# A change to a kernel

A Trainium2 kernel in raw Bass. Each change is traced through the code before it is run; then its result is given, and at the end why.

## The inputs

From the reference program:

~~~python
kernel_name = 'mk_sandwich_d2_jaxref_r8_be8f3e'
~~~

The reference program's inputs, by name, type and shape:

~~~text
L0_attn_x: float32 [4, 1024, 128]
L0_attn_Wqkv: float32 [384, 128]
L0_attn_Wout: float32 [128, 128]
L0_ffn_w_ln1: float32 [128]
L0_ffn_Wq: float32 [128, 1024]
L0_ffn_Wkva: float32 [128, 48]
L0_ffn_Wkvb: float32 [16, 512]
L0_ffn_Wo: float32 [1024, 128]
L0_ffn_w_ln2: float32 [128]
L0_ffn_Wgate: float32 [128, 8]
L0_ffn_expert_bias: float32 [8]
L0_ffn_Wg: float32 [8, 128, 64]
L0_ffn_Wu: float32 [8, 128, 64]
L0_ffn_Wd: float32 [8, 64, 128]
L0_ffn_sWg: float32 [1, 128, 64]
L0_ffn_sWu: float32 [1, 128, 64]
L0_ffn_sWd: float32 [1, 64, 128]
L1_attn_w_qkv: float32 [128, 384]
L1_ffn_U1: float32 [128, 32]
L1_ffn_V1: float32 [32, 512]
L1_ffn_b1: float32 [512]
L1_ffn_U2: float32 [512, 32]
L1_ffn_V2: float32 [32, 128]
L1_ffn_b2: float32 [128]
~~~

## The kernel

This version passes the check below. Parts that the changes do not touch are left out, as marked.

~~~python
from contextlib import ExitStack
import concourse.bass as bass
from concourse import mybir
import numpy as np
P = 128
F32 = mybir.dt.float32
BF16 = mybir.dt.bfloat16
ALU = mybir.AluOpType
ACT = mybir.ActivationFunctionType
AX_X = mybir.AxisListType.X
BATCH, T, C = 4, 1024, 128
TOK = BATCH * T
TILES = TOK // P
CH = 512
CT = CH // P
HALVES = T // CH
KB = T // P
HEADS, QUAD = 16, 4
NQ = HEADS // QUAD
ITEMS = BATCH * NQ
# ... lines 21 to 23 left out
VW = 32
EPS = 1e-5
BASE = 1
# ... lines 27 to 29 left out
LAT, ROPE, MD = 16, 32, 48
# ... lines 31 to 66 left out
def build(nc, ins, consts, out):
    stack = ExitStack()
    with stack:
# ... lines 70 to 72 left out
        def sem(name):
            phase_sems.append(nc.alloc_semaphore(name=name))
            nc.sync.sem_inc(phase_sems[-1], BASE)
# ... lines 76 to 95 left out
        o_d = scratch("o_d", [ITEMS, P, T])
        xx_d = scratch("xx_d", [TOK, C])
        x_res = sb("x_res", [P, TILES, C])
        identity = sb("identity", [P, P])
# ... lines 100 to 107 left out
        wout_m = sb("wout_m", [P, 2, C])
        ps = stack.enter_context(nc.psum_tensor("ps", [P, 8, UNIT], F32))
# ... lines 110 to 118 left out
        NB = 4
        q_buf = sb("q_buf", [P, NB, 3 * QUAD * T], BF16)
# ... lines 121 to 145 left out
        with nc.Block() as block:
# ... lines 147 to 153 left out
            def _(pool):
# ... lines 155 to 160 left out
                nc.gpsimd.tensor_copy(ident_bf[:, :], identity[:, :]).then_inc(c_const, 1)
# ... lines 162 to 191 left out
        def tiles_of(res, b, u):
            return res[:, bass.ds((b * HALVES + u) * CT, CT), :]
        class Norm:
# ... lines 195 to 204 left out
            def stats(self, dve, b, u, src):
                dve.wait_ge(self.s_ve, 2 * b + BASE)
                for t in range(CT):
                    i = nc.vector.bn_stats(self.bn[:, u, t, :], src[:, t, :])
                i.then_inc(self.s_bn, 1)
                wait_alone(dve, self.s_bn, 2 * b + u + 1)
                for t in range(CT):
                    i = nc.vector.bn_aggr(self.mv[:, u, t, :], self.bn[:, u, t, :])
                i.then_inc(self.s_mv, 1)
            def inverse(self, pool, b, u):
                wait_alone(pool, self.s_mv, 2 * b + u + 1, (self.s_out, 2 * b))
                nc.gpsimd.tensor_scalar(self.ve[:, u, :], self.mv[:, u, :, 1], EPS, None, ALU.add).then_inc(self.s_ve, 1)
# ... lines 217 to 225 left out
        class RootMean:
# ... lines 227 to 244 left out
            def inverse(self, pool, b, u):
                wait_alone(pool, self.s_ms, 2 * b + u + 1, (self.s_out, 2 * b))
                nc.gpsimd.tensor_scalar(self.ve[:, u, :], self.ms[:, u, :], EPS, None, ALU.add).then_inc(self.s_ve, 1)
# ... lines 248 to 259 left out
        def run_chunks(eng, body, front=(), rest=None):
            for step in front:
                step(0, 0)
            with eng.Fori(0, BATCH - 1) as b:
                body(b, 0, (b, 1))
                body(b, 1, (b + 1, 0))
                if rest is not None:
                    rest(b)
            body(BATCH - 1, 0, (BATCH - 1, 1))
            body(BATCH - 1, 1, None)
            if rest is not None:
                rest(BATCH - 1)
        def project_heads8(name, wq, wk, wv):
            area_at[0] = 0
            norm = Norm(name + "ln")
# ... lines 275 to 280 left out
            s_T = sem(name + "_T")
# ... lines 282 to 290 left out
            with nc.Block() as block:
                @block.vector
                def _(dve):
# ... lines 294 to 296 left out
                    with dve.Fori(0, BATCH) as b:
                        for u in range(2):
                            norm.stats(dve, b, u, tiles_of(x_res, b, u))
                        for u in range(2):
                            dve.wait_ge(s_T, 2 * b + BASE)
# ... lines 302 to 324 left out
                def _(pe):
                    with pe.Fori(0, BATCH) as b:
                        for u in range(2):
                            pe.wait_ge(norm.s_out, 2 * b + u + 1 + BASE)
                            pe.wait_ge(s_xT, 2 * b + BASE)
                            transpose_chunk(u, xn[:, u, :, :]).then_inc(s_T, 1)
# ... lines 331 to 342 left out
                def _(act):
                    with act.Fori(0, BATCH) as b:
                        for u in range(2):
                            act.wait_ge(s_T, 2 * b + u + 1 + BASE)
                            act.wait_ge(s_v, 2 * b + BASE)
                            nc.scalar.activation(xnT[:, u, :], ps[:, u, :], ACT.Copy).then_inc(s_xT, 1)
# ... lines 349 to 359 left out
                def _(sp):
# ... lines 361 to 374 left out
                    for u in range(2):
                        sp.wait_ge(s_st[u], 16 * 7 * BATCH + BASE)
        def attention(name, scale, latent, has_max, clip):
# ... lines 378 to 389 left out
            s_ld = [sem(f"{nm}_ld{s}") for s in range(NB)]
# ... lines 391 to 411 left out
            def clear(eng, slots, done):
                for s in slots:
                    eng.memset(q_buf[:, s, 0:6 * T].bitcast(F32), 0.0).then_inc(done, 1)
# ... lines 415 to 445 left out
            with nc.Block() as block:
                @block.sync
                def _(sp):
                    def load(b, i, off):
                        s = slot(i, off)
                        n = b * NQ + i + off
                        if latent:
                            for c in range(3):
                                for hf in range(2):
                                    t = 2 * c + hf
                                    sp.dma_start(qs[48 * hf:48 * hf + MD, s, c, :, :],
                                                 qm_d[bass.ds(n, 1), QTERM[t], :, :, :]
                                                 .rearrange("n r h t -> (n r) h t")).then_inc(s_ld[s], 16)
                            seq = b + (i + off) // NQ
                            for c in range(3):
                                sp.dma_start(ks[0:2 * MD, s, c, :],
                                             kterm_d[c][bass.ds(seq, 1), :, :]
                                             .rearrange("n r t -> (n r) t")).then_inc(s_ld[s], 16)
                            sp.dma_start(vs[:, s, :, :],
                                         vm_d[bass.ds(seq * T, T), :].rearrange("(k p) w -> p k w", p=P))\
                                .then_inc(s_ld[s], 16)
                        else:
                            seq = b + (i + off) // NQ
                            quad = (i + off) % NQ
                            for pr in range(2):
                                for t in range(6):
                                    sp.dma_start(qs[64 * pr + 8 * t:64 * pr + 8 * t + 8, s, 0, pr:QUAD:2, :],
                                                 q8_d[bass.ds(n, 1), pr, QTERM[t], :, :, :]
                                                 .rearrange("n d h t -> (n d) h t")).then_inc(s_ld[s], 16)
                                for t0, cnt in ((0, 3), (3, 2), (5, 1)):
                                    sp.dma_start(
                                        qs[64 * pr + 8 * t0:64 * pr + 8 * (t0 + cnt), s, 1, 0:2, :],
                                        k8_d[bass.ds(n, 1), pr, 0:cnt, :, :, :]
                                        .rearrange("n c d h t -> (n c d) h t")).then_inc(s_ld[s], 16)
                            if has_max:
                                for pr in range(2):
                                    sp.dma_start(qs[64 * pr + 48:64 * pr + 51, s, 0, pr:QUAD:2, :],
                                                 qs[51:54, s, 0, pr:QUAD:2, :])\
                                        .then_inc(s_ld[s], 16)
                            sp.dma_start(vs[:, s, :, :],
                                         v8_d[bass.ds(seq * T, T), quad * QUAD * VW:(quad + 1) * QUAD * VW]
                                         .rearrange("(k p) w -> p k w", p=P)).then_inc(s_ld[s], 16)
# ... lines 488 to 506 left out
                    def take_off_rows(half):
                        for s in (2 * half, 2 * half + 1):
                            for pr in range(2):
                                sp.dma_start(qs[64 * pr + 48:64 * pr + 51, s, 1, 0:2, :],
                                             minus_one.rearrange("p (a t) -> p a t", a=2))\
                                    .then_inc(s_oneld[half], 16)
# ... lines 513 to 542 left out
                def _(pe):
# ... lines 544 to 560 left out
                    def max_unit(m, b, i, off, k):
# ... lines 562 to 564 left out
                        if k == 0:
                            pe.wait_ge(s_ld[s], 16 * n_loads * uses(b, i, off) + BASE)
# ... lines 567 to 605 left out
                    def first():
                        pe.sem_inc(s_pv, PRING)
# ... lines 608 to 618 left out
                    def item(b, i, last):
# ... lines 620 to 623 left out
                        pe.wait_ge(s_ld[s], 16 * n_loads * uses(b, i) + BASE)
# ... lines 625 to 635 left out
                def _(act):
# ... lines 637 to 646 left out
                    run_items(act, item, lambda: act.sem_inc(s_e, S_BANKS))
# ... lines 648 to 667 left out
                def _(dve):
# ... lines 669 to 703 left out
                    def first():
                        if not latent:
                            clear(dve, (0, 1), s_clear[0])
                        if has_max:
                            dve.sem_inc(s_mr, M_BANKS)
# ... lines 709 to 739 left out
        def finish_heads8(name, wo):
            area_at[0] = 0
            norm = Norm(name + "ln")
            oT = work(2, NQ, CH)
            rden = work(2, CT, HEADS)
            on = work(2, CT, C)
            onT = work(2, CH)
            y = work(2, CT, C)
            s_ld = [sem(f"{name}_ld{u}") for u in range(2)]
            s_T = sem(name + "_T")
            s_rd = sem(name + "_rd")
            s_on = sem(name + "_on")
            s_T2 = sem(name + "_T2")
            s_c2 = sem(name + "_c2")
            s_y = sem(name + "_y")
# ... lines 755 to 757 left out
            with nc.Block() as block:
                @block.sync
                def _(sp):
                    def load(b, u, ahead):
                        sp.wait_ge(s_T, 8 * b + 4 * u + 1 + BASE)
                        sp.dma_start(oT[:, u, :, :],
                                     o_d[bass.ds(b * NQ, NQ), :, u * CH:(u + 1) * CH]
                                     .rearrange("n p t -> p n t")).then_inc(s_ld[u], 16)
                    run_chunks(sp, load)
                @block.tensor
                def _(pe):
                    pe.sem_inc(s_T, CT + 1)
                    if wo is not None:
                        pe.sem_inc(s_T2, 2)
                    def turn_outputs(b, u):
                        pe.wait_ge(s_ld[u], 16 * (b + 1) + BASE)
                        for t in range(CT):
                            pe.wait_ge(s_on, 8 * b + 4 * u + t + 1 + BASE)
                            for q in range(NQ):
                                i = nc.tensor.transpose(ps[:, banks[t], q * P:(q + 1) * P],
                                                        oT[:, u, q, t * P:(t + 1) * P], identity[:, :])
                            i.then_inc(s_T, 1)
                    def body(b, u, ahead):
                        if wo is not None:
                            pe.wait_ge(s_on, 8 * b + 4 * u + 4 + CT + BASE)
                            pe.wait_ge(s_c2, 2 * b + BASE)
                            transpose_chunk(2 + u, on[:, u, :, :]).then_inc(s_T2, 1)
                        if ahead is not None:
                            turn_outputs(*ahead)
                        if wo is not None:
                            pe.wait_ge(s_c2, 2 * b + u + 1 + BASE)
                            pe.wait_ge(s_yc, 2 * b + BASE)
                            for t in range(CT):
                                i = nc.tensor.matmul(ps[:, 4 + u, t * P:(t + 1) * P],
                                                     onT[:, u, t * P:(t + 1) * P], wo, start=True, stop=True)
                            i.then_inc(s_y, 1)
                    run_chunks(pe, body, (turn_outputs,))
                @block.scalar
                def _(act):
                    def body(b, u, ahead):
                        act.wait_ge(s_T2, 2 * b + u + 3 + BASE)
                        act.wait_ge(s_y, 2 * b + BASE)
                        nc.scalar.activation(onT[:, u, :], ps[:, 2 + u, :], ACT.Copy).then_inc(s_c2, 1)
                        act.wait_ge(s_y, 2 * b + u + 1 + BASE)
                        act.wait_ge(s_res, 2 * b + u + 1 + BASE)
                        nc.scalar.activation(y[:, u, :, :].rearrange("p a b -> p (a b)"), ps[:, 4 + u, :],
                                             ACT.Copy).then_inc(s_yc, 1)
                    if wo is not None:
                        run_chunks(act, body)
                @block.gpsimd
                def _(pool):
                    run_chunks(pool, lambda b, u, ahead: norm.inverse(pool, b, u))
                @block.vector
                def _(dve):
                    dve.sem_inc(s_on, CT)
                    dve.sem_inc(s_res, 2)
                    def normalise(b, u):
                        if wo is not None:
                            dve.wait_ge(s_T2, 2 * b + u + 1 + BASE)
                        for t in range(CT):
                            dve.wait_ge(s_T, 8 * b + 4 * u + t + 2 + CT + BASE)
                            o3 = ps[:, banks[t], :].rearrange("p (h w) -> p h w", w=VW)
                            nc.vector.reciprocal(rden[:, u, t, :], o3[:, :, 8]).then_inc(s_rd, 1)
                        for t in range(CT):
                            dve.wait_ge(s_rd, 8 * b + 4 * u + t + 1 + BASE)
                            o3 = ps[:, banks[t], :].rearrange("p (h w) -> p h w", w=VW)
                            nc.vector.tensor_tensor(
                                on[:, u, t, :].rearrange("p (h d) -> p h d", d=8), o3[:, :, 0:8],
                                rden[:, u, t, :].unsqueeze(2).to_broadcast([P, HEADS, 8]), ALU.mult)\
                                .then_inc(s_on, 1)
                    def body(b, u, ahead):
                        if ahead is not None:
                            normalise(*ahead)
                        if wo is not None:
# ... lines 832 to 844 stand in the diff
            norm = Norm(name + "ln")
            rms = RootMean(name + "rm")
            xr = work(2, CT, C)
            xrT = work(2, CH)
            JOBS = 7
            t_cos = work(2, CH)
            t_sin = work(2, CH)
            val = work(JOBS, CH)
            rest = work(JOBS, CH)
            parts = work(JOBS, 3, CH, dt=BF16)
            v_pad = work(2, CT, VW)
            xx = work(2, CT, C)
            table = {n: work(T, parts=consts[n].shape[0]) for n in TABLES}
            s_tab = sem(name + "_tab")
            s_xst = [sem(f"{name}_xst{u}") for u in range(2)]
            s_pad = sem(name + "_pad")
            s_T = sem(name + "_T")
            s_xT = sem(name + "_xT")
            s_v = sem(name + "_v")
            s_vp = sem(name + "_vp")
            s_vst = [sem(f"{name}_vst{u}") for u in range(2)]
            s_mm = sem(name + "_mm")
            s_cs = sem(name + "_cs")
            s_val = sem(name + "_val")
            s_p1 = sem(name + "_p1")
            s_r1 = sem(name + "_r1")
            s_p2 = sem(name + "_p2")
            s_p3 = sem(name + "_p3")
            s_st = [sem(f"{name}_st{j}") for j in range(JOBS)]
            tab = {True: ("cos_k", "sin_k"), False: ("cos_q", "sin_q")}
            def job(b, u, j):
                return b * 2 * JOBS + u * JOBS + j, (u * JOBS + j) % 2, (MD if j == 6 else P), j not in (4, 5)
            def stores(j):
                return 6 if j == JOBS - 1 else 3
# ... lines 879 to 881 left out
            def step_ahead(j, ahead, at):
                if ahead is not None and j in at:
                    at[j](*ahead)
            with nc.Block() as block:
                @block.vector
                def _(dve):
                    nc.vector.memset(v_pad, 0.0).then_inc(s_pad, 1)
                    dve.wait_ge(s_pad, 1 + BASE)
                    nc.vector.memset(v_pad[:, :, :, LAT:LAT + 1], 1.0).then_inc(s_pad, 1)
                    dve.sem_inc(s_cs, 2)
                    dve.wait_ge(s_tab, 16 * len(TABLES) + BASE)
                    def statistics(b, u):
                        norm.stats(dve, b, u, tiles_of(x_res, b, u))
                    def apply(b, u):
                        dve.wait_ge(rms.s_out, 2 * b + BASE)
                        dve.wait_ge(s_xst[u], 16 * b + BASE)
                        norm.apply(dve, b, u, tiles_of(x_res, b, u), xx[:, u, :, :])
# ... lines 899 to 903 left out
                    def jobs(b, u, ahead):
                        dve.wait_ge(s_v, 2 * b + u + 1 + BASE)
                        dve.wait_ge(s_vst[u], 16 * b + BASE)
                        nc.vector.tensor_copy(v_pad[:, u, :, 0:LAT],
                                              ps[:, 2 + u, 0:CT * LAT].rearrange("p (t r) -> p t r", t=CT))\
                            .then_inc(s_vp, 1)
                        for j in range(JOBS):
                            n, r, rows, rot = job(b, u, j)
                            dve.wait_ge(s_mm, n + 1 + JOBS + BASE)
                            if rot:
                                dve.wait_ge(s_val, n + BASE)
                                cs, sn = tab[j == 6]
                                nc.vector.tensor_tensor(t_cos[0:rows, r, :], ps[0:rows, 4 + 2 * r, :],
                                                        table[cs][:, u * CH:(u + 1) * CH], ALU.mult)
                                nc.vector.tensor_tensor(t_sin[0:rows, r, :], ps[0:rows, 5 + 2 * r, :],
                                                        table[sn][:, u * CH:(u + 1) * CH], ALU.mult)\
# ... lines 920 to 924 left out
                            if old is not None:
                                third_part(b, *old)
                            step_ahead(j, ahead, {0: statistics, 1: apply})
# ... lines 928 to 930 left out
                    run_chunks(dve, jobs, (statistics, apply), drain)
                @block.gpsimd
                def _(pool):
                    pool.sem_inc(rms.s_go, 1)
                    pool.sem_inc(s_val, 1)
                    pool.sem_inc(s_r1, JOBS)
# ... lines 937 to 942 left out
                    def jobs(b, u, ahead):
                        for j in range(JOBS):
                            n, r, rows, rot = job(b, u, j)
                            if rot:
                                wait_alone(pool, s_cs, n + 1 + 2, (s_r1, n + 1))
                                nc.gpsimd.tensor_tensor(val[0:rows, j, :], t_cos[0:rows, r, :],
                                                        t_sin[0:rows, r, :], ALU.add).then_inc(s_val, 1)
                            else:
                                pool.wait_ge(s_cs, n + 1 + 2 + BASE)
                                pool.wait_ge(s_val, n + 1 + BASE)
                                pool.sem_inc(s_val, 1)
# ... lines 954 to 962 left out
                def _(pe):
                    pe.sem_inc(s_mm, JOBS)
                    def turn(b, u):
                        pe.wait_ge(rms.s_out, 2 * b + u + 1 + BASE)
                        pe.wait_ge(s_xT, 2 * b + BASE)
                        transpose_chunk(u, xr[:, u, :, :]).then_inc(s_T, 1)
                    def jobs(b, u, ahead):
# ... lines 970 to 976 left out
                        for j in range(JOBS):
# ... lines 978 to 990 left out
                            step_ahead(j, ahead, {5: turn})
                    run_chunks(pe, jobs, (turn,))
                @block.scalar
                def _(act):
                    def squares(b, u):
                        act.wait_ge(norm.s_out, 2 * b + u + 1 + BASE)
                        rms.squares(act, b, u, xx[:, u, :, :])
                    def apply(b, u):
                        rms.apply(act, b, u, xx[:, u, :, :], xr[:, u, :, :], (s_T, 2 * b))
                    def copy_turned(b, u):
                        act.wait_ge(s_T, 2 * b + u + 1 + BASE)
                        act.wait_ge(s_mm, JOBS * (2 * b + u) + BASE)
                        nc.scalar.activation(xrT[:, u, :], ps[:, u, :], ACT.Copy, scale=w_sb["ln1"][:, 0:1])\
                            .then_inc(s_xT, 1)
                    def second_part(b, u, j):
                        n, r, rows, rot = job(b, u, j)
                        act.wait_ge(s_r1, n + 1 + JOBS + BASE)
                        nc.scalar.activation(parts[0:rows, j, 1, :], rest[0:rows, j, :], ACT.Copy)\
                            .then_inc(s_p2, 1)
                    def jobs(b, u, ahead):
                        for j in range(JOBS):
# ... lines 1012 to 1014 left out
                            nc.scalar.activation(parts[0:rows, j, 0, :], val[0:rows, j, :], ACT.Copy)\
                                .then_inc(s_p1, 1)
                            old = behind(u, j, 1)
                            if old is not None:
                                second_part(b, *old)
                            step_ahead(j, ahead, {1: squares, 3: apply, 5: copy_turned})
                    run_chunks(act, jobs, (squares, apply, copy_turned), lambda b: second_part(b, 1, JOBS - 1))
                @block.sync
                def _(sp):
                    sp.wait_ge(s_pad, 2 + BASE)
                    sp.sem_inc(s_p3, JOBS)
                    for n in TABLES:
                        sp.dma_start(table[n], consts[n]).then_inc(s_tab, 16)
                    def store_xx(b, u):
                        sp.wait_ge(norm.s_out, 2 * b + u + 1 + BASE)
                        sp.dma_start(xx_d[bass.ds(b * T + u * CH, CH), :].rearrange("(t p) c -> p t c", p=P),
                                     xx[:, u, :, :]).then_inc(s_xst[u], 16)
                    def jobs(b, u, ahead):
                        sp.wait_ge(s_vp, 2 * b + u + 1 + BASE)
                        sp.dma_start(vm_d[bass.ds(b * T + u * CH, CH), :].rearrange("(t p) w -> p t w", p=P),
                                     v_pad[:, u, :, :]).then_inc(s_vst[u], 16)
                        tok = slice(u * CH, (u + 1) * CH)
                        for j in range(JOBS):
                            n, r, rows, rot = job(b, u, j)
                            wait_alone(sp, s_p3, n + 1 + JOBS)
                            if j < 4:
                                for part in range(3):
                                    sp.dma_start(qm_d[bass.ds(b * NQ + j, 1), part, LAT:MD, :, tok]
                                                 .rearrange("n r h t -> (n r h) t"),
                                                 parts[:, j, part, :]).then_inc(s_st[j], 16)
                            elif j < 6:
                                for part in range(3):
                                    sp.dma_start(qm_d[bass.ds(b * NQ + 2 * (j - 4), 2), part, 0:LAT, :, tok]
                                                 .rearrange("n r h t -> n (r h) t"),
                                                 parts[:, j, part, :]).then_inc(s_st[j], 16)
                            else:
                                for t in range(6):
                                    sp.dma_start(kterm_d[t // 2][bass.ds(b, 1), (t % 2) * MD:(t % 2 + 1) * MD, tok]
                                                 .rearrange("n r t -> (n r) t"),
                                                 parts[0:MD, j, KTERM[t], :]).then_inc(s_st[j], 16)
                            step_ahead(j, ahead, {0: store_xx})
                    run_chunks(sp, jobs, (store_xx,))
                    for u in range(2):
                        sp.wait_ge(s_vst[u], 16 * BATCH + BASE)
                        sp.wait_ge(s_xst[u], 16 * BATCH + BASE)
                    for j in range(JOBS):
                        sp.wait_ge(s_st[j], 16 * stores(j) * 2 * BATCH + BASE)
        x2_res = v_buf[:, :, :].rearrange("p a b -> p (a b)").rearrange("p (t c) -> p t c", c=C)
        def finish_latent():
            name = "fl"
            area_at[0] = 0
            oT = work(2, NQ, CH)
            rden = work(2, CT, HEADS)
            on = work(2, CT, 2 * P)
            onT = work(2, 2, CH)
            xx = work(2, CT, C)
            s_xx = [sem(f"{name}_xx{u}") for u in range(2)]
            s_ld = [sem(f"{name}_ld{u}") for u in range(2)]
            s_T = sem(name + "_T")
            s_rd = sem(name + "_rd")
            s_on = sem(name + "_on")
            s_T2 = sem(name + "_T2")
            s_c2 = sem(name + "_c2")
            s_y = sem(name + "_y")
            s_x2 = sem(name + "_x2")
# ... lines 1080 to 1153 stand in the diff
            norm = Norm(name + "ln")
            rms = RootMean(name + "rm")
            GP = PAIRS + 1
            xr = work(2, CT, C)
            xrT = work(2, CH)
            prob = work(2, CT, EXPERTS)
            red = work(2, CT)
            cmp1 = work(2, CT, EXPERTS, EXPERTS)
            cmp2 = work(2, CT, EXPERTS, EXPERTS)
            rank = work(2, CT, EXPERTS)
            comb = work(2, CT, EXPERTS)
            combT = work(2, CH)
            silu = work(2, CH)
            hT = work(2, GP, CH)
            ffn = work(2, CT, C)
            s_T = sem(name + "_T")
            s_xT = sem(name + "_xT")
            s_lg = sem(name + "_lg")
            s_g = sem(name + "_g")
            s_gs = sem(name + "_gs")
            s_ex = sem(name + "_ex")
            s_cT = sem(name + "_cT")
            s_cc = sem(name + "_cc")
            s_gu = sem(name + "_gu")
            s_cb = sem(name + "_cb")
            s_si = sem(name + "_si")
            s_h = sem(name + "_h")
            s_hc = sem(name + "_hc")
            s_z = sem(name + "_z")
            s_ff = sem(name + "_ff")
            s_res = sem(name + "_res")
            GATE = 12
            with nc.Block() as block:
                @block.scalar
                def _(act):
                    with act.Fori(0, BATCH) as b:
                        for u in range(2):
                            rms.squares(act, b, u, tiles_of(x2_res, b, u))
                        for u in range(2):
                            rms.apply(act, b, u, tiles_of(x2_res, b, u), xr[:, u, :, :], (s_T, 2 * b))
                        for u in range(2):
                            act.wait_ge(s_T, 2 * b + u + 1 + BASE)
                            act.wait_ge(s_gu, 2 * GP * b + BASE)
                            nc.scalar.activation(xrT[:, u, :], ps[:, 0, :], ACT.Copy, scale=w_sb["ln2"][:, 0:1])\
# ... lines 1198 to 1201 left out
                        for u in range(2):
                            act.wait_ge(s_cT, 2 * b + u + 1 + BASE)
                            nc.scalar.activation(combT[0:EXPERTS, u, :], ps[0:EXPERTS, 1, :], ACT.Copy)\
# ... lines 1205 to 1214 left out
                def _(pool):
                    pool.sem_inc(rms.s_go, 1)
                    with pool.Fori(0, BATCH) as b:
                        for u in range(2):
                            rms.inverse(pool, b, u)
                        for u in range(2):
                            norm.inverse(pool, b, u)
                @block.tensor
                def _(pe):
                    with pe.Fori(0, BATCH) as b:
                        for u in range(2):
                            pe.wait_ge(rms.s_out, 2 * b + u + 1 + BASE)
                            pe.wait_ge(s_xT, 2 * b + u + BASE)
                            transpose_chunk(0, xr[:, u, :, :]).then_inc(s_T, 1)
# ... lines 1229 to 1236 left out
                        for u in range(2):
                            pe.wait_ge(s_g, GATE * (2 * b + u + 1) + BASE)
                            pe.wait_ge(s_cc, 2 * b + u + BASE)
                            for t in range(CT):
                                i = nc.tensor.transpose(ps[0:EXPERTS, 1, t * P:(t + 1) * P], comb[:, u, t, :],
                                                        identity[:, :])
# ... lines 1243 to 1269 left out
                def _(dve):
                    dve.sem_inc(s_h, 2)
                    def gate(b, u):
# ... lines 1273 to 1305 left out
                        nc.vector.tensor_reduce(red[:, u, :], comb[:, u, :, :], AX_X, ALU.add).then_inc(s_gs, 1)
                        dve.wait_ge(s_gs, 2 * (2 * b + u) + 1 + BASE)
                        nc.vector.reciprocal(red[:, u, :], red[:, u, :]).then_inc(s_gs, 1)
# ... lines 1309 to 1312 left out
                    with dve.Fori(0, BATCH) as b:
# ... lines 1314 to 1316 left out
                        for u in range(2):
                            dve.wait_ge(s_z, 2 * b + BASE)
                            for j in range(GP):
# ... lines 1320 to 1323 left out
                                nc.vector.tensor_tensor(hT[0:rows, u, j, :], ps[0:rows, 4 + r, :],
                                                        silu[0:rows, r, :], ALU.mult).then_inc(s_h, 1)
# ... lines 1326 to 1330 left out
                        for u in range(2):
                            dve.wait_ge(s_z, 2 * b + u + 1 + BASE)
                            dve.wait_ge(s_res, 2 * b + BASE)
                            nc.vector.tensor_tensor(ffn[:, u, :, :],
                                                    ps[:, 6 + u, :].rearrange("p (t c) -> p t c", c=C),
                                                    tiles_of(x2_res, b, u), ALU.add).then_inc(s_ff, 1)
                            dve.wait_ge(s_ff, 2 * b + u + 1 + BASE)
                            norm.stats(dve, b, u, ffn[:, u, :, :])
                        for u in range(2):
                            norm.apply(dve, b, u, ffn[:, u, :, :], ffn[:, u, :, :])
                            dve.wait_ge(norm.s_out, 2 * b + u + 1 + BASE)
                            nc.vector.tensor_tensor(tiles_of(x_res, b, u), tiles_of(x_res, b, u), ffn[:, u, :, :],
                                                    ALU.add).then_inc(s_res, 1)
        def low_rank_ffn():
            name = "lf"
            area_at[0] = 0
            norm = Norm(name + "a")
# ... lines 1348 to 1356 left out
            s_T = sem(name + "_T")
# ... lines 1358 to 1360 left out
            s_y = sem(name + "_y")
# ... lines 1362 to 1366 left out
            with nc.Block() as block:
                @block.vector
                def _(dve):
                    dve.sem_inc(s_yb, 2)
# ... lines 1371 to 1373 left out
                    def front(b, u):
                        norm.stats(dve, b, u, tiles_of(x_res, b, u))
                        dve.wait_ge(s_T, 2 * b + BASE)
                        norm.apply(dve, b, u, tiles_of(x_res, b, u), xn[:, u, :, :])
                    def body(b, u, ahead):
                        if not isinstance(b, int):
                            front(b + 1, u)
                        dve.wait_ge(s_y, 2 * b + u + 3 + BASE)
                        dve.wait_ge(s_res, 2 * b + BASE)
                        nc.vector.tensor_tensor(y[:, u, :, :],
                                                ps[:, y_bank0 + u, :].rearrange("p (t c) -> p t c", c=C),
                                                w_sb["b2"][:, :].unsqueeze(1).to_broadcast([P, CT, C]), ALU.add)\
                            .then_inc(s_yb, 1)
                        dve.wait_ge(s_yb, 2 * b + u + 3 + BASE)
                        norm2.stats(dve, b, u, y[:, u, :, :])
                        norm2.apply(dve, b, u, y[:, u, :, :], y[:, u, :, :])
                        dve.wait_ge(norm2.s_out, 2 * b + u + 1 + BASE)
                        nc.vector.tensor_tensor(tiles_of(x_res, b, u), tiles_of(x_res, b, u), y[:, u, :, :],
                                                ALU.add).then_inc(s_res, 1)
                    run_chunks(dve, body, (front, lambda b, u: front(0, 1)))
                @block.gpsimd
                def _(pool):
                    def body(b, u, ahead):
                        if not isinstance(b, int):
                            norm.inverse(pool, b + 1, u)
                        norm2.inverse(pool, b, u)
# ... lines 1400 to 1402 left out
                def _(pe):
                    pe.sem_inc(s_h, FB + 1)
                    pe.sem_inc(s_y, 2)
# ... lines 1406 to 1410 left out
                    def turn(b, u):
                        pe.wait_ge(norm.s_out, 2 * b + u + 1 + BASE)
                        pe.wait_ge(s_xT, 2 * b + BASE)
                        transpose_chunk(u, xn[:, u, :, :]).then_inc(s_T, 1)
                    def body(b, u, ahead):
                        pe.wait_ge(s_xT, 2 * b + u + 1 + BASE)
                        for f in range(FB):
                            pe.wait_ge(s_gl, FB * (2 * b + u) + f + 1 + BASE)
                            nc.tensor.matmul(ps[:, h_bank0 + f, :], w1[:, f * P:(f + 1) * P], xnT[:, u, :],
                                             start=True, stop=True).then_inc(s_h, 1)
                        if ahead is not None:
                            turn(*ahead)
                        pe.wait_ge(s_yb, 2 * b + u + 1 + BASE)
                        pe.wait_ge(s_gl, FB * (2 * b + u + 2) + BASE)
                        for t in range(CT):
                            for f in range(FB):
                                i = nc.tensor.matmul(ps[:, y_bank0 + u, t * P:(t + 1) * P],
                                                     hT[:, u, f, t * P:(t + 1) * P], w2[:, f, :],
                                                     start=(f == 0), stop=(f == FB - 1))
                        i.then_inc(s_y, 1)
# ... lines 1431 to 1433 left out
                def _(act):
                    act.sem_inc(s_gl, FB)
                    def copy_turned(b, u):
                        act.wait_ge(s_T, 2 * b + u + 1 + BASE)
                        act.wait_ge(s_h, FB * (2 * b + u) + 1 + BASE)
                        nc.scalar.activation(xnT[:, u, :], ps[:, u, :], ACT.Copy).then_inc(s_xT, 1)
                    def body(b, u, ahead):
                        act.wait_ge(s_y, 2 * b + u + 1 + BASE)
                        for f in range(FB):
                            act.wait_ge(s_h, FB * (2 * b + u + 1) + f + 2 + BASE)
                            nc.scalar.activation(hT[:, u, f, :], ps[:, h_bank0 + f, :], ACT.Gelu_apprx_tanh,
                                                 bias=w_sb["b1"][:, f:f + 1]).then_inc(s_gl, 1)
                        if ahead is not None:
                            copy_turned(*ahead)
                    run_chunks(act, body, (copy_turned,))
                @block.sync
                def _(sp):
                    def body(b, u, ahead):
                        sp.wait_ge(s_res, 2 * b + u + 1 + BASE)
                        sp.dma_start(out.rearrange("b (t p) c -> p (b t) c", p=P)
                                     [:, bass.ds((b * HALVES + u) * CT, CT), :],
                                     tiles_of(x_res, b, u)).then_inc(s_st[u], 16)
                    run_chunks(sp, body)
                    for u in range(2):
                        sp.wait_ge(s_st[u], 16 * BATCH + BASE)
# ... lines 1459 to 1540 left out
~~~

## The check

Each version is built for the chip and then run in the instruction-level simulator with its race detector on. The run must end, and the outputs must be finite and agree with the reference within bounds. A version can fail by a data race, a semaphore race, a deadlock, NaN or inf, wrong values, a read of memory that it has not written, or a refusal by the build. The simulator fills memory that was never written with NaN and refuses most reads of bytes that still belong to an earlier tile.

## Change 1, to the kernel above

~~~diff
--- before.py
+++ after.py
@@ -832,13 +832,16 @@
                             dve.wait_ge(s_yc, 2 * b + u + 1 + BASE)
                         else:
                             dve.wait_ge(s_on, 8 * b + 4 * u + 4 + CT + BASE)
+                        if u == 1:
+                            add(b, 0)
+                        norm.stats(dve, b, u, (y if wo is not None else on)[:, u, :, :])
+                    def add(b, u):
                         src = (y if wo is not None else on)[:, u, :, :]
-                        norm.stats(dve, b, u, src)
                         norm.apply(dve, b, u, src, src)
                         dve.wait_ge(norm.s_out, 2 * b + u + 1 + BASE)
                         nc.vector.tensor_tensor(tiles_of(x_res, b, u), tiles_of(x_res, b, u), src, ALU.add)\
                             .then_inc(s_res, 1)
-                    run_chunks(dve, body, (normalise,))
+                    run_chunks(dve, body, (normalise,), lambda b: add(b, 1))
         def project_latent():
             name = "pl"
             area_at[0] = 0
@@ -1080,74 +1083,80 @@
             with nc.Block() as block:
                 @block.sync
                 def _(sp):
-                    with sp.Fori(0, BATCH) as b:
-                        for u in range(2):
-                            sp.wait_ge(s_T, 8 * b + BASE)
-                            sp.dma_start(oT[:, u, :, :],
-                                         o_d[bass.ds(b * NQ, NQ), :, u * CH:(u + 1) * CH]
-                                         .rearrange("n p t -> p n t")).then_inc(s_ld[u], 16)
-                            sp.wait_ge(s_x2, 2 * b + BASE)
-                            sp.dma_start(xx[:, u, :, :],
-                                         xx_d[bass.ds(b * T + u * CH, CH), :].rearrange("(t p) c -> p t c", p=P))\
-                                .then_inc(s_xx[u], 16)
+                    def load(b, u, ahead):
+                        sp.wait_ge(s_T, 8 * b + 4 * u + 1 + BASE)
+                        sp.dma_start(oT[:, u, :, :],
+                                     o_d[bass.ds(b * NQ, NQ), :, u * CH:(u + 1) * CH]
+                                     .rearrange("n p t -> p n t")).then_inc(s_ld[u], 16)
+                        sp.wait_ge(s_x2, 2 * b + u + 1 + BASE)
+                        sp.dma_start(xx[:, u, :, :],
+                                     xx_d[bass.ds(b * T + u * CH, CH), :].rearrange("(t p) c -> p t c", p=P))\
+                            .then_inc(s_xx[u], 16)
+                    run_chunks(sp, load)
                 @block.tensor
                 def _(pe):
-                    with pe.Fori(0, BATCH) as b:
-                        for u in range(2):
-                            pe.wait_ge(s_ld[u], 16 * (b + 1) + BASE)
+                    pe.sem_inc(s_T, CT + 1)
+                    pe.sem_inc(s_T2, 3)
+                    def turn_outputs(b, u):
+                        pe.wait_ge(s_ld[u], 16 * (b + 1) + BASE)
+                        for t in range(CT):
+                            pe.wait_ge(s_on, 8 * b + 4 * u + t + 1 + BASE)
+                            for q in range(NQ):
+                                i = nc.tensor.transpose(ps[:, t % 2, q * P:(q + 1) * P],
+                                                        oT[:, u, q, t * P:(t + 1) * P], identity[:, :])
+                            i.then_inc(s_T, 1)
+                    def body(b, u, ahead):
+                        pe.wait_ge(s_on, 8 * b + 4 * u + 4 + 2 + BASE)
+                        pe.wait_ge(s_c2, 4 * b + BASE)
+                        for half in range(2):
                             for t in range(CT):
-                                pe.wait_ge(s_on, 8 * b + 4 * u + t + 1 + BASE)
-                                for q in range(NQ):
-                                    i = nc.tensor.transpose(ps[:, t % 2, q * P:(q + 1) * P],
-                                                            oT[:, u, q, t * P:(t + 1) * P], identity[:, :])
-                                i.then_inc(s_T, 1)
-                        for u in range(2):
-                            pe.wait_ge(s_on, 8 * b + 4 * u + 4 + 2 + BASE)
-                            pe.wait_ge(s_c2, 4 * b + BASE)
+                                i = nc.tensor.transpose(ps[:, 2 + 2 * u + half, t * P:(t + 1) * P],
+                                                        on[:, u, t, half * P:(half + 1) * P], identity[:, :])
+                            i.then_inc(s_T2, 1)
+                        if ahead is not None:
+                            turn_outputs(*ahead)
+                        pe.wait_ge(s_c2, 4 * b + 2 * u + 2 + BASE)
+                        pe.wait_ge(s_x2, 2 * b + u + 1 + BASE)
+                        for t in range(CT):
                             for half in range(2):
-                                for t in range(CT):
-                                    i = nc.tensor.transpose(ps[:, 2 + 2 * u + half, t * P:(t + 1) * P],
-                                                            on[:, u, t, half * P:(half + 1) * P], identity[:, :])
-                                i.then_inc(s_T2, 1)
-                        for u in range(2):
-                            pe.wait_ge(s_c2, 4 * b + 2 * u + 2 + BASE)
-                            pe.wait_ge(s_x2, 2 * b + BASE)
-                            for t in range(CT):
-                                for half in range(2):
-                                    i = nc.tensor.matmul(ps[:, 6 + u, t * P:(t + 1) * P],
-                                                         onT[:, u, half, t * P:(t + 1) * P], wout_m[:, half, :],
-                                                         start=(half == 0), stop=(half == 1))
-                            i.then_inc(s_y, 1)
+                                i = nc.tensor.matmul(ps[:, 6 + u, t * P:(t + 1) * P],
+                                                     onT[:, u, half, t * P:(t + 1) * P], wout_m[:, half, :],
+                                                     start=(half == 0), stop=(half == 1))
+                        i.then_inc(s_y, 1)
+                    run_chunks(pe, body, (turn_outputs,))
                 @block.scalar
                 def _(act):
-                    with act.Fori(0, BATCH) as b:
-                        for u in range(2):
-                            for half in range(2):
-                                act.wait_ge(s_T2, 4 * b + 2 * u + half + 1 + BASE)
-                                act.wait_ge(s_y, 2 * b + BASE)
-                                nc.scalar.activation(onT[:, u, half, :], ps[:, 2 + 2 * u + half, :], ACT.Copy)\
-                                    .then_inc(s_c2, 1)
+                    def body(b, u, ahead):
+                        for half in range(2):
+                            act.wait_ge(s_T2, 4 * b + 2 * u + half + 4 + BASE)
+                            act.wait_ge(s_y, 2 * b + BASE)
+                            nc.scalar.activation(onT[:, u, half, :], ps[:, 2 + 2 * u + half, :], ACT.Copy)\
+                                .then_inc(s_c2, 1)
+                    run_chunks(act, body)
                 @block.vector
                 def _(dve):
                     dve.sem_inc(s_on, 2)
-                    with dve.Fori(0, BATCH) as b:
-                        for u in range(2):
-                            dve.wait_ge(s_T2, 4 * b + BASE)
-                            for t in range(CT):
-                                dve.wait_ge(s_T, 8 * b + 4 * u + t + 1 + BASE)
-                                o3 = ps[:, t % 2, :].rearrange("p (h w) -> p h w", w=VW)
-                                nc.vector.reciprocal(rden[:, u, t, :], o3[:, :, LAT]).then_inc(s_rd, 1)
-                                dve.wait_ge(s_rd, 8 * b + 4 * u + t + 1 + BASE)
-                                nc.vector.tensor_tensor(
-                                    on[:, u, t, :].rearrange("p (h d) -> p h d", d=LAT), o3[:, :, 0:LAT],
-                                    rden[:, u, t, :].unsqueeze(2).to_broadcast([P, HEADS, LAT]), ALU.mult)\
-                                    .then_inc(s_on, 1)
-                        for u in range(2):
-                            dve.wait_ge(s_y, 2 * b + u + 1 + BASE)
-                            dve.wait_ge(s_xx[u], 16 * (b + 1) + BASE)
+                    dve.sem_inc(s_x2, 2)
+                    def normalise(b, u):
+                        dve.wait_ge(s_T2, 4 * b + 2 * u + 1 + BASE)
+                        for t in range(CT):
+                            dve.wait_ge(s_T, 8 * b + 4 * u + t + 2 + CT + BASE)
+                            o3 = ps[:, t % 2, :].rearrange("p (h w) -> p h w", w=VW)
+                            nc.vector.reciprocal(rden[:, u, t, :], o3[:, :, LAT]).then_inc(s_rd, 1)
+                            dve.wait_ge(s_rd, 8 * b + 4 * u + t + 1 + BASE)
                             nc.vector.tensor_tensor(
-                                tiles_of(x2_res, b, u), ps[:, 6 + u, :].rearrange("p (t c) -> p t c", c=C),
-                                xx[:, u, :, :], ALU.add).then_inc(s_x2, 1)
+                                on[:, u, t, :].rearrange("p (h d) -> p h d", d=LAT), o3[:, :, 0:LAT],
+                                rden[:, u, t, :].unsqueeze(2).to_broadcast([P, HEADS, LAT]), ALU.mult)\
+                                .then_inc(s_on, 1)
+                    def body(b, u, ahead):
+                        if ahead is not None:
+                            normalise(*ahead)
+                        dve.wait_ge(s_y, 2 * b + u + 1 + BASE)
+                        dve.wait_ge(s_xx[u], 16 * (b + 1) + BASE)
+                        nc.vector.tensor_tensor(
+                            tiles_of(x2_res, b, u), ps[:, 6 + u, :].rearrange("p (t c) -> p t c", c=C),
+                            xx[:, u, :, :], ALU.add).then_inc(s_x2, 1)
+                    run_chunks(dve, body, (normalise,))
         def experts():
             name = "me"
             area_at[0] = 0
~~~

### Trace

1. Hunks.
 - finish_heads8, vector: `norm.stats` stays in `body`. `norm.apply`, the `s_out` wait and the `x_res` add move into `add(b, u)`. `add(b, 0)` runs inside body(b, 1) before its statistics, and `add(b, 1)` runs as `rest`. Touches `on` or `y`, mv/rstd, `s_out`, `s_res`.
 - finish_latent, sync: a load of `oT` and `xx` per chunk, with waits on `s_T` and `s_x2` per chunk.
 - tensor: `s_T` preloaded with 5, `s_T2` with 3; `turn_outputs` runs one chunk ahead. Banks 0, 1 for turns, 2 to 5 for `on`, 6 and 7 for y.
 - scalar: the `s_T2` wait becomes +4.
 - vector: `s_x2` preloaded with 2; `normalise` runs one chunk ahead.

2. finish_latent, sync (BASE left out of all counts below). `oT[:, u]` waits for `s_T` >= 8b+4u+1, which less the 5 preloaded is 8b+4u-4 real increments. Turn (b-1, u) ends at 8(b-1)+4u+4 = 8b+4u-4, which is exact. `xx[:, u]` waits for 2b+u+1, less 2 is 2b+u-1, and the add of (b-1, u) is number 2(b-1)+u+1 = 2b+u-1, also exact. For (0,0) and (0,1) the waits ask 1 and 5 of `s_T`, and 1 and 2 of `s_x2`; the preloads meet them. Each `s_ld[u]` and `s_xx[u]` has one transfer in flight, since the next is issued only after its consumer ran.

3. Turns on banks 0 and 1. Tile n = 8b+4u+t waits for `s_on` >= n+1, which with the preload of 2 means n-1 real multiplies, so tile n-2 has been read. That is the previous user of bank t % 2. DVE waits for n+2+CT = n+6 on `s_T`, or n+1 real turns. For n = 0, 8 and 31 both relations hold.

4. `on` in finish_latent. `normalise(b, u)` waits for `s_T2` >= 4b+2u+1, or 4b+2u-2 real. The transposes of (b-1, u) end at 4(b-1)+2u+2, the same number. PE reads `on` after `s_on` >= 8b+4u+6, which is 8b+4u+4 multiplies, all of chunk (b, u). Act asks 4b+2u+half+1 real `s_T2`. The overwrite of banks 2 to 5 waits for `s_c2` >= 4b, covering the copies of b-1. `onT` is protected by `s_y` >= 2b, and banks 6 and 7 by real `s_x2` >= 2b+u-1.

5. Can the latent order deadlock? PE runs turn(0,0), T2(0,0), turn(0,1), y(0,0), T2(0,1), turn(1,0), y(0,1). DVE runs norm(0,0), norm(0,1), add(0,0), norm(1,0), add(0,1). Norm(1,0) needs T2(0,0) and turn(1,0), both before y(0,1) on PE. Turn(1,0) needs load(1,0) of `oT`; SP reaches it after load(0,1), whose `xx` wait is met by preloads. Load(1,1) follows the `xx` wait on add(0,0), whose DVE place is early. At the end, body(3,1) has no ahead and y(3,1) feeds the last add. No cycle.

6. finish_heads8 with `wo` given. DVE now runs norm(b,1), stats(b,0), norm(b+1,0), add(b,0), stats(b,1), add(b,1). Source is `y`. Act overwrites `y[:, u]` only after `s_res` >= 2b+u+1, less 2 is 2b+u-1 adds, so add(b-1, u) is done. Pool's inverse(b, 0) asks `s_out` 2b, produced by add(b-1, 1) in `rest`; inverse(b, 1) asks the same 2b and its statistics come after add(b, 0), which needs only inverse(b, 0). Act's y(b,1) needs 2b adds, done before body(b,0). This path holds together in the printed lines.

7. finish_heads8 with `wo` None: then `src` is `on[:, u]`. Does `on[:, 0]` survive from stats(b,0) to add(b,0)? Body(0,1) is called with ahead = (1, 0), and starts with
 `if ahead is not None: normalise(*ahead)`,
 whose multiply writes `on[:, u, t, :]` for u = 0, t = 0..3. Only after it stands `if u == 1: add(b, 0)`. There are two slots, and slot 0 still holds chunk (0,0), measured but neither normalised nor added. It is replaced by chunk (1,0). Formerly apply and add stood in body(0,0), before this write. The guard on `s_T2` is skipped for None and would not concern `add` anyway. The statistics of (0,0) are then applied to data of (1,0), so `x_res` becomes wrong; in addition chunk (1,0) gets normalised in place before its own statistics.

8. Is the new read also unordered? After norm(1,0), `s_on` will stand at 4+12 = 16. The wait before add(0,0) is `8 * b + 4 * u + 4 + CT` = 0+4+4+4 = 12, which covers norm(0,1) only. The four multiplies of norm(1,0), increments 13 to 16, are not waited for. Then `norm.apply(dve, 0, 0, src, src)` reads `on[:, 0]` and writes it. The Pool chain behind it starts from stats(0,0), issued before those multiplies, so it says nothing about them. The Trainium skill's Vector engine page says the pipeline drain does not make a same-engine read after write safe without a semaphore. PE is not between them either.

9. The rest of `apply` is in lines left out. If it waits for some DVE result of its own first, the multiplies could be covered and only the wrong values of step 7 would remain. `inverse` on Pool prepares the variance side, and `stats` uses an explicit wait between `bn_stats` and `bn_aggr`. The calls of `finish_heads8` are also left out. The many `wo is not None` branches, and the `else` wait on `s_on`, have a purpose only if None is passed.

10. In the last body(3,1) ahead is None, so add(3,0) sees intact data; chunks (0,0), (1,0) and (2,0) are hit. The loop trips in the None form already fail at b = 0.

11. Weighing. The latent rewrite and the given-`wo` form are consistent. The None form has a certain fault: slot 0 of `on` is rewritten before its deferred apply, with no wait on those multiplies. The race detector should meet the unordered write and read in the first trip, before outputs are compared. Forecast: a data race on `on[:, 0]`; wrong values are second, should a hidden wait in `apply` order the pair.

Verdict before the run: it fails with a data race (chance of passing: 7 in 100).

### Result

The version failed with a data race.

~~~text
RaceCondition: Single-core race (core 0)
READ(q_buf) without proper synchronization with prior op WRITE(q_buf) which is DVE instruction #3440, but this READ is only synchronized with DVE instructions through #3439.
Prior Instruction I-25372 : DVE TensorTensor wait:S[f1_rd]>=R[DVE_tmp_25369] out=[dt.float32@q_buf_set+4304:[[24576, 128], [1, 128]]] in=[dt.float32@ps_set:[[4096, 128], [32, 16], [1, 8]], dt.float32@q_buf_set+4176:[[24576, 128], [1, 16], [0, 8]]] op=AluOpType.mult  update:S[f1_on]++1
Current Instruction I-25387 : DVE TensorScalarPtr wait:S[f1ln_rstd]>=R[DVE_tmp_25341] out=[dt.float32@q_buf_set+4304:[[24576, 128], [1, 128]]] in=[dt.float32@q_buf_set+4304:[[24576, 128], [1, 128]], dt.float32@q_buf_set+48:[[24576, 128], [1, 1]], dt.float32@q_buf_set+72:[[24576, 128], [1, 1]]] op0=AluOpType.subtract reverse0=False op1=AluOpType.mult reverse1=False apply_transpose=False is_tensor_scalar_addr=False is_scalar_tensor_tensor=False is_tensor_tensor_scan=False negate_second_output=False 
~~~

## Trying a fix

Steps 7 and 8 found it: #3440 (I-25372) is the last `on[:, 0]` multiply of `normalise(1, 0)`; I-25387 is the deferred apply in `add(0, 0)`, ordered only through #3439. The None form must postpone that overwrite until after the add; a wait alone would leave wrong data.

~~~diff
--- before.py
+++ after.py
@@ -827,5 +827,5 @@
                                 .then_inc(s_on, 1)
                     def body(b, u, ahead):
-                        if ahead is not None:
+                        if wo is not None and ahead is not None:
                             normalise(*ahead)
                         if wo is not None:
@@ -836,4 +836,6 @@
                             add(b, 0)
                         norm.stats(dve, b, u, (y if wo is not None else on)[:, u, :, :])
+                        if wo is None and ahead is not None:
+                            normalise(*ahead)
                     def add(b, u):
                         src = (y if wo is not None else on)[:, u, :, :]
~~~

In the None form the order becomes stats(b,0), normalise(b,1), add(b,0), stats(b,1), normalise(b+1,0), add(b,1). Each slot is added before its overwrite, and normalisation still stands between statistics and add. The `s_on` wait asks 8b+4u+4 real multiplies, all issued earlier. No space or count changes. The form with `wo` and the latent rewrite stay as they are; wrong values there, hidden by this stop, are the main risk. Chance of passing: 85 in 100.

The patched version passed the check.

The pass confirms the None order in the simulator; the patched version was not run on a chip. The patch cures the fault: slot 0 is added before its refill. It gives up only running the look-ahead `normalise` before the statistics in that form.

"the last `on[:, 0]` multiply" is false: +4304 with 128 columns is tile 0, the first of four. "normalisation still stands between" fails for chunk (3,1), whose `ahead` is None.

## Why change 1 failed

The rule that decides the case is the message's own: a read needs a wait or an explicit drain that covers the write, even on the same engine. Step 7 adds that a slot must not be refilled before its last deferred use.

In the passing kernel, statistics, apply and add of (b, 0) all ended in `body(b, 0)`, before slot 0 was rewritten.

A chip is harmed too: even in perfect order, statistics of (0, 0) meet data of (1, 0). The stale read itself is less likely there, since three more multiplies follow the first, and the Trainium skill's Vector engine page measured one intervening op removing it.

The trace in hindsight. The forecast of the trace was right. Step 8 decided it with the unwaited multiplies, and step 7 found the reuse of slot 0.

Step 10 is false: "so add(3,0) sees intact data". `body(2, 1)` runs `normalise(3, 0)` and then `add(2, 0)`, which applies in place to `on[:, 0]`, so chunk (3,0) is changed before its statistics, as step 7 says of (1,0).

The result settles step 9's two doubts, which rested on left-out lines: no wait in `apply` covers the reported multiply, and a call with `wo` None exists. The wrong values of step 7 were never compared, because the race ended the run. The patched version has neither fault; its pass agrees with steps 2 to 5 on the latent rewrite in the simulator.

To carry over. When the apply or add of a chunk is deferred past the point where a look-ahead stage writes, check for each variant of the source buffer that its slot is not refilled first, and that a wait before the read covers the newest writes to that slot.
